# A change to a kernel

A Trainium2 kernel in raw Bass. Each change is traced through the code before it is run; then its result is given, and at the end why.

## The inputs

From the reference program:

~~~python
kernel_name = 'mk_decoder_preln_d1_seqx_r4_b667c4'
~~~

The reference program's inputs, by name, type and shape:

~~~text
x: float32 [4, 512, 256]
ctx_1024: float32 [4, 1601, 256]
L0_attn_Wz_f: float32 [256, 256]
L0_attn_bz_f: float32 [256]
L0_attn_Wh_f: float32 [256, 256]
L0_attn_bh_f: float32 [256]
L0_attn_Wz_b: float32 [256, 256]
L0_attn_bz_b: float32 [256]
L0_attn_Wh_b: float32 [256, 256]
L0_attn_bh_b: float32 [256]
L0_attn_W_out: float32 [512, 256]
L0_attn_b_out: float32 [256]
L0_xattn_Wq: float32 [256, 256]
L0_xattn_Wk: float32 [256, 256]
L0_xattn_Wv: float32 [256, 256]
L0_ffn_Wq: float32 [256, 512]
L0_ffn_bq: float32 [512]
L0_ffn_bn_gamma: float32 [64]
L0_ffn_bn_beta: float32 [64]
L0_ffn_sub_key0: float32 [32, 32]
L0_ffn_sub_key1: float32 [32, 32]
L0_ffn_expert_down: float32 [256, 256]
L0_ffn_expert_up: float32 [256, 256]
~~~

## The kernel

This version passes the check below. Parts that the changes do not touch are left out, as marked.

~~~python
import concourse.bass as bass
from concourse import mybir
from contextlib import ExitStack
F32 = mybir.dt.float32
F32R = mybir.dt.float32r
ALU = mybir.AluOpType
ACT = mybir.ActivationFunctionType
AX = mybir.AxisListType
P = 128
BATCH, SEQ, D = 4, 512, 256
TOKENS = BATCH * SEQ
TPB = SEQ // P
TILES = TOKENS // P
DC = D // P
CTX = 1601
CT = -(-CTX // P)
CLAST = CTX - (CT - 1) * P
CPAD = CTX + CTX % 2
PIECES = DC * -(-CTX // SEQ) + (CT - 1) // 2 + 1
RAW = 4
LN_EPS = BN_EPS = 1e-5
NORM_EPS = 1e-12
HEADS, QD = 8, 64
HALF = QD // 2
KEYS, TOPK, EXPERTS = 32, 4, 256
QC = HEADS * QD // P
ATT_SCALE = float(D) ** -0.5
class Stage:
    def __init__(self, nc, ctx, name):
        self.nc, self.ctx, self.name = nc, ctx, name
    def sb(self, name, shape, dt=F32):
        return self.ctx.enter_context(self.nc.sbuf_tensor(f"{self.name}_{name}", shape, dt))
    def ps(self, name, shape, dt=F32):
        return self.ctx.enter_context(self.nc.psum_tensor(f"{self.name}_{name}", shape, dt))
    def sem(self, name):
        return self.ctx.enter_context(self.nc.semaphore(f"{self.name}_{name}"))
# ... lines 37 to 51 left out
def split_products(pe, out, pairs):
    n = len(pairs)
    for i, ((lh, ll), (rh, rl)) in enumerate(pairs):
        pe.matmul(out, lh, rh, start=(i == 0), stop=False)
        pe.matmul(out, lh, rl, start=False, stop=False)
        last = pe.matmul(out, ll, rh, start=False, stop=(i == n - 1))
    return last
def rstd_head(dve, link, var, ve):
    link(dve.tensor_scalar(ve, var, LN_EPS, None, ALU.add))
def rstd_tail(dve, link, ve, root, y, t, u, rstd):
    link(dve.reciprocal(y, root))
    link(dve.tensor_tensor(t, y, y, ALU.mult))
    link(dve.scalar_tensor_tensor(out=u, in0=t, scalar=-0.5, in1=ve, op0=ALU.mult, op1=ALU.mult))
    return dve.scalar_tensor_tensor(out=rstd, in0=u, scalar=1.5, in1=y, op0=ALU.add, op1=ALU.mult)
def stage_gru(nc, keep, d):
    x_all, ident, mv2 = keep["x"], keep["ident"], keep["mv2"]
    Mh, Ml, WvTh, WvTl = keep["Mh"], keep["Ml"], keep["WvTh"], keep["WvTl"]
    q0h, q0l = keep["qT0"]
    with ExitStack() as ctx:
        st = Stage(nc, ctx, "gru")
# ... lines 72 to 81 left out
        mv1 = st.sb("mv1", [P, TILES, 2])
        stats2 = st.sb("stats2", [P, TILES, 6])
        ve, root, y0, t0, u0, rstd = (st.sb(n, [P, TILES]) for n in ("ve", "root", "y0", "t0", "u0", "rstd"))
        xn = st.sb("xn", [P, 2, TPB, D])
        xTh = st.sb("xTh", [P, 2, DC, SEQ], F32R)
        xTl = st.sb("xTl", [P, 2, DC, SEQ], F32R)
        z, c, sg, r, g = (st.sb(n, [P, 2, SEQ]) for n in ("z", "c", "sg", "r", "g"))
        hT = st.sb("hT", [P, 2, 2 * DC, SEQ])
        pT = st.ps("pT", [P, DC, SEQ])
        pP = st.ps("pP", [P, 4, SEQ])
        pO = st.ps("pO", [P, 2, 2, D])
        GATES = ("Wz_f", "Wh_f", "Wz_b", "Wh_b")
        def last_bank(t):
            return pO[:, t, 0] if t < 2 else pT[:, t - 2, 0:D]
        ld_x = [st.sem(f"ld_x{b}") for b in range(BATCH)]
        ld_w = [st.sem(f"ld_{n}") for n in GATES]
        ld_wa, ld_small, ld_wout = (st.sem(n) for n in ("ld_wa", "ld_small", "ld_wout"))
        dve_chain, ident_set, ident_ready = st.sem("dve_chain"), st.sem("ident_set"), st.sem("ident_ready")
        ve_ready, root_ready, nbias_ready = st.sem("ve_ready"), st.sem("root_ready"), st.sem("nbias_ready")
        wh_ready, wl_pool, wl_dve = st.sem("wh_ready"), st.sem("wl_pool"), st.sem("wl_dve")
        prep_mm, prep_hi, prep_lo = st.sem("prep_mm"), st.sem("prep_hi"), st.sem("prep_lo")
        xn_ready, xT_mm, xTh_ready, xTl_ready = (st.sem(n) for n in ("xn_ready", "xT_mm", "xTh_ready", "xTl_ready"))
        proj_mm, gates, relu_ready, g_ready, zg_ready, h_ready = (
            st.sem(n) for n in ("proj_mm", "gates", "relu_ready", "g_ready", "zg_ready", "h_ready"))
        ve2_ready, x0_mm, x0_high, x0_low, q0_mm, q0_high = (
            st.sem(n) for n in ("ve2_ready", "x0_mm", "x0_high", "x0_low", "q0_mm", "q0_high"))
        xb_ready, out_mm, x2_ready = st.sem("xb_ready"), st.sem("out_mm"), st.sem("x2_ready")
        ld_piece = [st.sem(f"ld_piece{n}") for n in range(RAW)]
        piece_hi, piece_lo, pad_set = st.sem("piece_hi"), st.sem("piece_lo"), st.sem("pad_set")
        pieces = context_pieces(d, keep, 0)
        FIRST = 6
        UNITS = 2 * DC
        def pieces_at(n):
            left = BATCH * UNITS - FIRST
            return range(PIECES * (n - FIRST) // left, PIECES * (n + 1 - FIRST) // left) if n >= FIRST else range(0)
        with nc.Block() as block:
# ... lines 118 to 134 left out
            def _(pool):
                pool.memset(ident[:], 0.0).then_inc(ident_set, 1)
                pool.wait_ge(ident_set, 1)
                pool.affine_select(out=ident[:], in_=ident[:], compare_op=ALU.not_equal, fill=1.0, base=0,
                                   pattern=[[-1, P]], channel_multiplier=1).then_inc(ident_ready, 1)
                for m in (0, 2):
                    pool.wait_ge(wh_ready, m + 1)
                    pool.tensor_tensor(wl[:, m], w[:, m], wh[:, m].bitcast(F32), ALU.subtract).then_inc(wl_pool, 1)
                for m in (keep["cTh"][0], keep["cTl"][0]):
                    pool.memset(m[:, :, CTX:CPAD].bitcast(F32), 0.0).then_inc(pad_set, 1)
                pool.wait_ge(pad_set, 2)
                pool.wait_ge(ld_small, 32)
                for b in range(BATCH):
                    for u in range(UNITS):
                        n = b * UNITS + u
                        for i in pieces_at(n):
                            pool.wait_ge(piece_hi, i + 1)
                            _, raw, hi, lo = pieces[i]
                            pool.tensor_tensor(lo, raw(i % RAW), hi.bitcast(F32), ALU.subtract).then_inc(piece_lo, 1)
                        pool.wait_ge(gates, 3 * n + 1)
                        pool.wait_ge(g_ready, n + 1)
                        pool.tensor_tensor(z[:, u % 2], z[:, u % 2], g[:, u % 2], ALU.mult).then_inc(zg_ready, 1)
                        if u == 1:
                            pool.wait_ge(xn_ready, b + 1)
                            xb = x_all[:, b * TPB:(b + 1) * TPB, :]
                            pool.tensor_tensor(xb, xb, bout[:].unsqueeze(1).broadcast_to([P, TPB, D]),
                                               ALU.add).then_inc(xb_ready, 1)
            @block.scalar
            def _(act):
                for m in (0, 2):
                    act.dma_start(w[:, m], d[GATES[m]].rearrange("(k p) n -> p k n", p=P)).then_inc(ld_w[m], 16)
                act.dma_start(bias[:], d["gate_bias"]).then_inc(ld_small, 16)
                act.dma_start(bout[:], d["b_out"].partition_broadcast(P)).then_inc(ld_small, 16)
                act.wait_ge(ve_ready, 1)
                act.activation(root[:, 0:TPB], ve[:, 0:TPB], ACT.Sqrt).then_inc(root_ready, 1)
                for m in range(2):
                    act.wait_ge(ld_w[m], 16)
                    act.activation(wh[:, m], w[:, m], ACT.Copy).then_inc(wh_ready, 1)
                def high(b):
                    act.wait_ge(xT_mm, b + 1)
                    if b >= 2:
                        act.wait_ge(proj_mm, 2 * UNITS * (b - 1))
                    for k in range(DC):
                        last = act.activation(xTh[:, b % 2, k], pT[:, k], ACT.Copy)
                    last.then_inc(xTh_ready, 1)
# ... lines 180 to 185 left out
                for b in range(BATCH):
                    for u in range(UNITS):
# ... lines 188 to 196 left out
                        act.activation(z[:, u % 2], zp, ACT.Sigmoid,
                                       bias=bias[:, 2 * way, ch:ch + 1]).then_inc(gates, 1)
                        act.activation(c[:, u % 2], zp, ACT.Sigmoid, scale=-1.0,
                                       bias=nbias[:, 2 * way, ch:ch + 1]).then_inc(gates, 1)
                        act.wait_ge(proj_mm, 2 * n + 2)
                        if n >= 2:
                            act.wait_ge(g_ready, n - 1)
                        act.activation(sg[:, u % 2], pP[:, (2 * n + 1) % 4], ACT.Sigmoid,
                                       bias=bias[:, 2 * way + 1, ch:ch + 1]).then_inc(gates, 1)
                        if n == 0:
                            act.wait_ge(ve_ready, 2)
                            act.activation(root[:, TPB:TILES], ve[:, TPB:TILES], ACT.Sqrt).then_inc(root_ready, 1)
                        if u == 2 and b + 1 < BATCH:
                            high(b + 1)
                        if n == UNITS - 1:
                            act.wait_ge(prep_mm, 1)
                            act.activation(Mh[:], pO[:, 0], ACT.Copy).then_inc(prep_hi, 1)
                            act.wait_ge(ld_wa, 48)
                            act.activation(WvTh[:], wvT[:], ACT.Copy).then_inc(prep_hi, 1)
                act.wait_ge(ve2_ready, 1)
                act.activation(root[:, 0:TPB], ve[:, 0:TPB], ACT.Sqrt).then_inc(root_ready, 1)
                for k in range(DC):
                    act.wait_ge(x0_mm, k + 1)
# ... lines 220 to 224 left out
            def _(dve):
                chained = [0]
                def link(ins):
                    chained[0] += 1
                    ins.then_inc(dve_chain, 1)
                    dve.wait_ge(dve_chain, chained[0])
                def moments(tiles, out, stat):
                    for t in tiles:
                        last = dve.bn_stats(stat[:, t], x_all[:, t])
                    link(last)
                    for t in tiles:
                        last = dve.bn_aggr(out[:, t], stat[:, t])
                    link(last)
                def normalise(b):
                    if b >= 2:
                        dve.wait_ge(xT_mm, b - 1)
                    for t in range(TPB):
                        i = b * TPB + t
                        last = dve.tensor_scalar(xn[:, b % 2, t], x_all[:, i], mv1[:, i, 0:1], rstd[:, i:i + 1],
                                                 ALU.subtract, ALU.mult)
                    last.then_inc(xn_ready, 1)
                def low(b):
                    dve.wait_ge(xTh_ready, b + 1)
                    if b >= 2:
                        dve.wait_ge(proj_mm, 2 * UNITS * (b - 1))
                    for k in range(DC):
                        last = dve.tensor_tensor(xTl[:, b % 2, k], pT[:, k], xTh[:, b % 2, k].bitcast(F32),
                                                 ALU.subtract)
                    last.then_inc(xTl_ready, 1)
                def weight_low(m):
                    dve.wait_ge(wh_ready, m + 1)
                    dve.tensor_tensor(wl[:, m], w[:, m], wh[:, m].bitcast(F32), ALU.subtract).then_inc(wl_dve, 1)
                def variances(n, a, e):
                    for b in range(a // TPB, e // TPB):
                        dve.wait_ge(ld_x[b], 16)
                    moments(range(a, e), mv1, stats)
                    dve.tensor_scalar(ve[:, a:e], mv1[:, a:e, 1], LN_EPS, None, ALU.add).then_inc(ve_ready, 1)
                    dve.wait_ge(ve_ready, n + 1)
                def inverse_roots(n, a, e):
                    dve.wait_ge(root_ready, n + 1)
                    link(rstd_tail(dve, link, ve[:, a:e], root[:, a:e], y0[:, a:e], t0[:, a:e], u0[:, a:e],
                                   rstd[:, a:e]))
                variances(0, 0, TPB)
                inverse_roots(0, 0, TPB)
                normalise(0)
                weight_low(1)
                low(0)
                dve.wait_ge(ld_small, 32)
                dve.tensor_scalar(nbias[:], bias[:], -1.0, None, ALU.mult).then_inc(nbias_ready, 1)
                weight_low(3)
                variances(1, TPB, TILES)
                def scan(b, u):
                    n = b * UNITS + u
                    dve.wait_ge(zg_ready, n + 1)
                    dve.wait_ge(gates, 3 * n + 2)
                    if b >= 2 and u == 0:
                        dve.wait_ge(out_mm, TPB * (b - 1))
                    keepg, add = c[:, u % 2], z[:, u % 2]
                    if u >= DC:
                        keepg, add = c[:, u % 2, ::-1], z[:, u % 2, ::-1]
                    dve.tensor_tensor_scan(hT[:, b % 2, u], keepg, add, 0.0, ALU.mult, ALU.add).then_inc(h_ready, 1)
                def residual(b):
                    dve.wait_ge(xb_ready, b + 1)
                    xb = x_all[:, b * TPB:(b + 1) * TPB, :]
                    if b < BATCH - 1:
                        for n in range(2):
                            dve.wait_ge(out_mm, TPB * b + 2 * (n + 1))
                            last = dve.tensor_tensor(xb[:, 2 * n:2 * n + 2], pO[:, n], xb[:, 2 * n:2 * n + 2], ALU.add)
                    else:
                        for t in range(TPB):
                            dve.wait_ge(out_mm, TPB * b + t + 1)
                            last = dve.tensor_tensor(xb[:, t], last_bank(t), xb[:, t], ALU.add)
                    last.then_inc(x2_ready, 1)
                    dve.wait_ge(x2_ready, b + 1)
                    if b < BATCH - 1:
                        moments(range(b * TPB, (b + 1) * TPB), mv2, stats2)
                for b in range(BATCH):
                    for u in range(UNITS):
# ... lines 303 to 305 left out
                        dve.tensor_scalar(r[:, u % 2], hp, bias[:, 2 * way + 1, ch:ch + 1], 0.0,
                                          ALU.add, ALU.max).then_inc(relu_ready, 1)
                        dve.wait_ge(relu_ready, n + 1)
                        if n >= 2:
                            dve.wait_ge(zg_ready, n - 1)
                        dve.scalar_tensor_tensor(out=g[:, u % 2], in0=sg[:, u % 2], scalar=0.5, in1=r[:, u % 2],
                                                 op0=ALU.min, op1=ALU.add).then_inc(g_ready, 1)
                        if n >= 1:
                            scan((n - 1) // UNITS, (n - 1) % UNITS)
                        if n == 0:
                            inverse_roots(1, TPB, TILES)
                            normalise(1)
                        if u == 1 and b + 2 < BATCH:
                            normalise(b + 2)
                        if u == 2 and b + 1 < BATCH:
                            low(b + 1)
                        if n == UNITS:
                            dve.wait_ge(prep_hi, 1)
                            dve.tensor_tensor(Ml[:], pO[:, 0], Mh[:].bitcast(F32), ALU.subtract).then_inc(prep_lo, 1)
                            dve.wait_ge(prep_hi, 2)
                            dve.tensor_tensor(WvTl[:], wvT[:], WvTh[:].bitcast(F32), ALU.subtract).then_inc(prep_lo, 1)
                        if u == 0 and b >= 2:
                            residual(b - 2)
                            if b == 2:
                                dve.tensor_scalar(ve[:, 0:TPB], mv2[:, 0:TPB, 1], LN_EPS, None, ALU.add)\
                                    .then_inc(ve2_ready, 1)
                    if b == BATCH - 1:
                        residual(b - 1)
                scan(BATCH - 1, UNITS - 1)
                dve.wait_ge(root_ready, 3)
                link(rstd_tail(dve, link, ve[:, 0:TPB], root[:, 0:TPB], y0[:, 0:TPB], t0[:, 0:TPB], u0[:, 0:TPB],
                               rstd[:, 0:TPB]))
                dve.wait_ge(xT_mm, BATCH - 1)
                for t in range(TPB):
                    last = dve.tensor_scalar(xn[:, 0, t], x_all[:, t], mv2[:, t, 0:1], rstd[:, t:t + 1],
                                             ALU.subtract, ALU.mult)
                last.then_inc(xn_ready, 1)
                for k in range(DC):
                    dve.wait_ge(x0_high, k + 1)
                    dve.tensor_tensor(xTl[:, 0, k], pP[:, k], xTh[:, 0, k].bitcast(F32), ALU.subtract).then_inc(x0_low, 1)
                residual(BATCH - 1)
                for k in range(DC):
# ... lines 348 to 350 left out
            def _(pe):
                def attention_weights():
                    pe.wait_ge(ld_wa, 48)
                    for ch in range(DC):
                        for k in range(DC):
                            last = pe.matmul(pO[:, 0, ch], wa[:, 0, k, ch * P:(ch + 1) * P], wa[:, 1, k],
                                             start=(k == 0), stop=(k == DC - 1))
                    last.then_inc(prep_mm, 1)
                def transposes(b):
                    pe.wait_ge(xn_ready, b + 1)
                    if b >= 1:
                        pe.wait_ge(xTl_ready, b)
                    for k in range(DC):
                        for t in range(TPB):
                            last = pe.transpose(pT[:, k, t * P:(t + 1) * P], xn[:, b % 2, t, k * P:(k + 1) * P],
                                                ident[:])
                    last.then_inc(xT_mm, 1)
                def output(b, t):
                    if t == 0:
                        pe.wait_ge(h_ready, UNITS * (b + 1))
                        if b >= 1:
                            pe.wait_ge(x2_ready, b)
                    for k in range(2 * DC):
                        last = pe.matmul(pO[:, t // 2, t % 2], hT[:, b % 2, k, t * P:(t + 1) * P], wout[:, k],
                                         start=(k == 0), stop=(k == 2 * DC - 1))
                    last.then_inc(out_mm, 1)
                def last_output(b):
                    pe.wait_ge(x2_ready, b)
                    for k in range(2 * DC):
                        if k == 2 * DC - 2:
                            pe.wait_ge(xn_ready, BATCH + 1)
                            pe.wait_ge(gates, 3 * BATCH * UNITS)
                            pe.wait_ge(relu_ready, BATCH * UNITS)
                            for c in range(DC):
                                for t in range(TPB):
                                    mm = pe.transpose(pP[:, c, t * P:(t + 1) * P], xn[:, 0, t, c * P:(c + 1) * P],
                                                      ident[:])
                                mm.then_inc(x0_mm, 1)
                        pe.wait_ge(h_ready, UNITS * b + k + 1)
                        for t in range(TPB):
# ... lines 391 to 433 left out
def stage_attention(nc, keep, d):
    x_all, ident, mv2, mv3 = keep["x"], keep["ident"], keep["mv2"], keep["mv3"]
# ... lines 436 to 438 left out
    KB = -(-CPAD // SEQ)
    RING = 3
    GROUPS = [range(i, min(i + 4, CT)) for i in range(0, CT, 4)]
    NG = len(GROUPS)
# ... lines 443 to 462 left out
    SLOTS = [at_tile(g) for g in range(TILES + 2)]
# ... lines 464 to 466 left out
    with ExitStack() as ctx:
        st = Stage(nc, ctx, "att")
        ve, root, y0, t0, u0, rstd = (st.sb(n, [P, TILES]) for n in ("ve", "root", "y0", "t0", "u0", "rstd"))
        xn = st.sb("xn", [P, TPB, D])
# ... lines 471 to 485 left out
        dve_chain, root_ready, ve_ready, xn_ready = (st.sem(n) for n in ("dve_chain", "root_ready", "ve_ready", "xn_ready"))
# ... lines 487 to 494 left out
        def pieces_at(g):
            b, q = g // TPB, -(-PIECES // TPB)
            if b + 1 >= BATCH:
                n = PIECES * (BATCH - 1) + g - TPB * (BATCH - 1)
                return range(n, min(n + 1, len(pieces)))
            return range(b * PIECES + min(q * (g % TPB), PIECES), b * PIECES + min(q * (g % TPB + 1), PIECES))
# ... lines 501 to 513 left out
        def wait_overwrite(eng, it):
            kind, a, i = it
            if kind == "X" and a >= 2:
                eng.wait_ge(bank_full, place[("Q", a - 1, DC - 1)] + 1)
            elif kind == "Q" and a >= 2:
                eng.wait_ge(score_mm, KB * TPB * (a - 1))
            elif kind == "P" and a >= 1:
                eng.wait_ge(value_mm, NG * (a - 1) + i + 1)
            elif kind == "V" and a >= 2:
                eng.wait_ge(bank_full, place[("O", a - 2, 0)] + 1)
        with nc.Block() as block:
            @block.sync
            def _(sp):
                for n, (src, raw, _, _) in enumerate(pieces):
                    if n >= RAW:
                        sp.wait_ge(piece_lo, n - RAW + 1)
                    sp.dma_start(raw(n % RAW), src).then_inc(ld_piece[n % RAW], 16)
            @block.gpsimd
            def _(pool):
                for m in (cTh[1], cTl[1]):
                    pool.memset(m[:, :, CTX:CPAD].bitcast(F32), 0.0).then_inc(pad_set, 1)
                for g in range(TILES):
                    for i in pieces_at(g):
                        pool.wait_ge(piece_hi, i + 1)
                        b = i // PIECES + 1
                        if 2 <= b < BATCH:
                            pool.wait_ge(value_mm, NG * TPB * (b - 1))
                        _, raw, hi, lo = pieces[i]
                        pool.tensor_tensor(lo, raw(i % RAW), hi.bitcast(F32), ALU.subtract).then_inc(piece_lo, 1)
            @block.scalar
            def _(act):
                act.wait_ge(ve_ready, 1)
                act.activation(root[:, TPB:], ve[:, TPB:], ACT.Sqrt).then_inc(root_ready, 1)
                def high(it):
                    n = place[it]
                    act.wait_ge(bank_full, n + 1)
                    wait_overwrite(act, it)
                    to, bank = half(it, 0, n)
                    act.activation(to, bank, ACT.Copy).then_inc(bank_high, 1)
                def values(g):
                    act.wait_ge(value_mm, NG * (g + 1))
                    act.wait_ge(rinv_ready, g + 1)
                    if g >= 2:
                        act.wait_ge(bank_full, place[("V", g - 2, 0)] + 1)
                    act.activation(val[:, g % 2], pA[:, 0:D], ACT.Copy, scale=rinv[:, g % 2:g % 2 + 1])\
                        .then_inc(val_ready, 1)
                for g in range(TILES + 2):
# ... lines 561 to 580 left out
                    if g == TILES - 1:
                        act.wait_ge(ve_ready, 2)
                        act.activation(root[:, 0:TPB], ve[:, 0:TPB], ACT.Sqrt).then_inc(root_ready, 1)
            @block.vector
            def _(dve):
                chained = [0]
                def link(ins):
                    chained[0] += 1
                    ins.then_inc(dve_chain, 1)
                    dve.wait_ge(dve_chain, chained[0])
                def inverse_roots(a, e):
                    return rstd_tail(dve, link, ve[:, a:e], root[:, a:e], y0[:, a:e], t0[:, a:e], u0[:, a:e],
                                     rstd[:, a:e])
                def normalise(b):
                    if b >= 2:
                        dve.wait_ge(bank_full, place[("X", b - 1, DC - 1)] + 1)
                    for t in range(TPB):
                        i = (b % BATCH) * TPB + t
                        mv = mv2 if b < BATCH else mv3
                        last = dve.tensor_scalar(xn[:, t], x_all[:, i], mv[:, i, 0:1], rstd[:, i:i + 1],
                                                 ALU.subtract, ALU.mult)
                    last.then_inc(xn_ready, 1)
                def low(it):
                    n = place[it]
                    dve.wait_ge(bank_high, halved[it] + 1)
                    wait_overwrite(dve, it)
                    to, bank = half(it, 1, n)
                    dve.tensor_tensor(to, bank, half(it, 0, n)[0].bitcast(F32), ALU.subtract).then_inc(bank_free, 1)
                def output(g):
                    n = place[("O", g, 0)]
                    dve.wait_ge(bank_full, n + 1)
                    dve.tensor_tensor(x_all[:, g], pR[:, n % RING, 0:D], x_all[:, g], ALU.add).then_inc(bank_free, 1)
                    dve.wait_ge(bank_free, n + 1)
                    link(dve.bn_stats(stats[:, g], x_all[:, g]))
                    dve.bn_aggr(mv3[:, g], stats[:, g]).then_inc(x3_ready, 1)
                def row_max(g):
                    h = g % 2
                    for j in range(KB):
                        dve.wait_ge(score_mm, KB * g + j + 1)
                        last = dve.tensor_reduce(mx[:, h, j:j + 1], pS[:, j * SEQ:min((j + 1) * SEQ, CTX)], AX.X, ALU.max)
                    link(last)
                    link(dve.tensor_reduce(tmax[:, h:h + 1], mx[:, h], AX.X, ALU.max))
                    dve.tensor_scalar(nmax[:, h:h + 1], tmax[:, h:h + 1], -ATT_SCALE, None, ALU.mult).then_inc(max_ready, 1)
# ... lines 624 to 628 left out
                link(last)
                dve.tensor_scalar(ve[:, TPB:], mv2[:, TPB:, 1], LN_EPS, None, ALU.add).then_inc(ve_ready, 1)
                for g in range(TILES + 2):
                    if 0 <= g - 1 < TILES:
# ... lines 633 to 644 left out
                    if g == 0:
                        dve.wait_ge(root_ready, 1)
                        link(inverse_roots(TPB, TILES))
                    if g % TPB == 0 and g // TPB + 1 < BATCH:
                        normalise(g // TPB + 1)
                    if g == TPB + 1:
                        dve.wait_ge(x3_ready, TPB)
                        dve.tensor_scalar(ve[:, 0:TPB], mv3[:, 0:TPB, 1], LN_EPS, None, ALU.add).then_inc(ve_ready, 1)
                    if g == TILES - 1:
                        dve.wait_ge(root_ready, 2)
                        link(inverse_roots(0, TPB))
                        normalise(BATCH)
            @block.tensor
            def _(pe):
# ... lines 659 to 672 left out
                def item(it):
# ... lines 674 to 691 left out
                    if kind == "X":
                        pe.wait_ge(xn_ready, a)
                        for t in range(TPB):
                            last = pe.transpose(bank[:, t * P:(t + 1) * P], xn[:, t, i * P:(i + 1) * P], ident[:])
# ... lines 696 to 721 left out
def stage_ffn(nc, keep, d):
    x_all, ident, mv3 = keep["x"], keep["ident"], keep["mv3"]
    wqh, wql = keep["wqh"], keep["wql"]
    PER = 2
    GROUPS = TILES // PER
    HALVES = 2 * HEADS
    ROW = KEYS + TOPK
    ABOVE = 8.0
    FIRSTS = EXPERTS // KEYS
    COLS = PER * P
    WEIGH, SUM = 5, 3
    PB = 3
    QS = BATCH * QC
    ES = BATCH * DC
    with ExitStack() as ctx:
        st = Stage(nc, ctx, "ffn")
# ... lines 738 to 747 left out
        ve, root, y0, t0, u0, rstd = (st.sb(n, [P, TILES]) for n in ("ve", "root", "y0", "t0", "u0", "rstd"))
        xn = st.sb("xn", [P, 2, TPB, D])
# ... lines 750 to 780 left out
        def query_bank(n):
            return pO[:, n % 4] if n % 4 < 2 else pS[:, n % 4 - 2]
        def expert_bank(m):
            return pO[:, m % 4] if m % 4 < 2 else pT[:, m % 4 - 2]
        ld_down, ld_small, ld_key, ld_up = st.sem("ld_down"), st.sem("ld_small"), st.sem("ld_key"), st.sem("ld_up")
        zeroed, pair_ready, const_ready, dve_chain = (st.sem(n) for n in ("zeroed", "pair_ready", "const_ready", "dve_chain"))
        ve_ready, root_ready, down_high, down_low = (st.sem(n) for n in ("ve_ready", "root_ready", "down_high", "down_low"))
        keyn_ready, key_mm, key_ready = st.sem("keyn_ready"), st.sem("key_mm"), st.sem("key_ready")
        xn_ready, xT_mm, xTh_ready, xTl_ready = (st.sem(n) for n in ("xn_ready", "xT_mm", "xTh_ready", "xTl_ready"))
# ... lines 790 to 800 left out
        ADD = WEIGH + 2
        POOL_ADDS = TILES - WEIGH
        FIRST_POOL, FIRST_ACT = 2, 4
        LEFT = TILES - WEIGH + 1
        LASTS = TILES - PER
        SHARE = 5
        def wait_query(eng, n, chunks):
            if n < FIRST_POOL:
                eng.wait_ge(q_ready_dve, QC * n + chunks)
            elif n < FIRST_ACT:
                eng.wait_ge(q_ready_pool, QC * (n - FIRST_POOL) + chunks)
            else:
                eng.wait_ge(q_ready_act, QC * (n - FIRST_ACT) + chunks)
        def outer(eng, i, a, b):
            n, t = i // PER, i % PER
            shape = [P, b - a, FIRSTS, KEYS]
            return eng.tensor_tensor(prod[:, i % PB, a:b].rearrange("p h (i j) -> p h i j", j=KEYS),
                                     first[:, n % 2, t, a:b].unsqueeze(3).broadcast_to(shape),
                                     second[:, n % 2, t, a:b].unsqueeze(2).broadcast_to(shape), ALU.mult)
        with nc.Block() as block:
            @block.sync
            def _(sp):
# ... lines 823 to 832 left out
                for i in range(TILES):
                    sp.wait_ge(y_ready, i + 1)
                    sp.dma_start(o[i], x_all[:, i]).then_inc(stored, 16)
                sp.wait_ge(stored, 16 * TILES)
            @block.gpsimd
            def _(pool):
# ... lines 839 to 856 left out
                def add_output(i):
                    pool.wait_ge(out_read, i + 1)
                    pool.tensor_tensor(x_all[:, i], y[:, i % 2], x_all[:, i], ALU.add).then_inc(y_ready, 1)
                for i in range(TILES):
                    n, t = i // PER, i % PER
# ... lines 862 to 878 left out
            def _(act):
                act.wait_ge(ve_ready, 1)
                act.activation(root[:, TPB:], ve[:, TPB:], ACT.Sqrt).then_inc(root_ready, 1)
                def high(b):
                    act.wait_ge(xT_mm, b)
                    for k in range(DC):
                        last = act.activation(xTs[b][0][:, k], pT[:, k], ACT.Copy)
                    last.then_inc(xTh_ready, 1)
                act.wait_ge(ld_small, 32)
                for b in range(BATCH):
# ... lines 889 to 895 left out
                    if b == 0:
                        act.wait_ge(ve_ready, 2)
                        act.activation(kroot[:], k2[:], ACT.Sqrt).then_inc(root_ready, 1)
                        act.wait_ge(ld_down, 16)
                        act.activation(dnh[:], down[:], ACT.Copy).then_inc(down_high, 1)
                act.wait_ge(ve_ready, 3)
                act.activation(broot[:], bve[:], ACT.Sqrt).then_inc(root_ready, 1)
                def normed(n):
                    for c in range(QC):
                        q = qT[:, c, n * COLS:(n + 1) * COLS]
                        act.activation(q, q, ACT.Identity, scale=bn[:, 0:1], bias=bn[:, 1:2])\
                            .then_inc(q_ready_act, 1)
                def squared(n):
                    if n >= 1:
                        act.wait_ge(norm_mm, n)
                    for c in range(QC):
                        wait_query(act, n, c + 1)
                        last = act.activation(sq[:, c], qT[:, c, n * COLS:(n + 1) * COLS], ACT.Square)
                    last.then_inc(sq_ready, 1)
                def norm_root(n):
                    act.wait_ge(n2_ready, n + 1)
                    act.activation(nroot[:, n % 2], n2[:, n % 2], ACT.Sqrt).then_inc(nroot_ready, 1)
                def exponentials(i):
                    n, t = i // PER, i % PER
                    act.wait_ge(s_ready, i + 1)
                    if n >= 2:
                        act.wait_ge(weights_ready, n - 1)
                    act.activation(e[:, n % 2, t], s[:, n % 2, t, :, 0:KEYS], ACT.Exp).then_inc(e_ready, 1)
                def read_output(i):
                    act.wait_ge(out_mm, i + 1)
                    if i >= 2:
                        act.wait_ge(y_ready, i - 1)
                    act.activation(y[:, i % 2], pO[:, i % 2, 0:D], ACT.Copy).then_inc(out_read, 1)
# ... lines 929 to 956 left out
            def _(dve):
                chained = [0]
                def note(ins):
                    ins.then_inc(dve_chain, 1)
                    chained[0] += 1
                    return chained[0]
                def need(count):
                    dve.wait_ge(dve_chain, count)
                def link(ins):
                    need(note(ins))
                def normalise(b):
                    if b >= 3:
                        dve.wait_ge(xT_mm, b - 2)
                    for t in range(TPB):
                        i = b * TPB + t
                        last = dve.tensor_scalar(xn[:, b % 2, t], x_all[:, i], mv3[:, i, 0:1], rstd[:, i:i + 1],
                                                 ALU.subtract, ALU.mult)
                    last.then_inc(xn_ready, 1)
                def low(b):
                    dve.wait_ge(xTh_ready, b)
                    for k in range(DC):
                        last = dve.tensor_tensor(xTs[b][1][:, k], pT[:, k], xTs[b][0][:, k].bitcast(F32), ALU.subtract)
                    last.then_inc(xTl_ready, 1)
                dve.tensor_scalar(ve[:, TPB:], mv3[:, TPB:, 1], LN_EPS, None, ALU.add).then_inc(ve_ready, 1)
                dve.wait_ge(root_ready, 1)
                link(rstd_tail(dve, link, ve[:, TPB:], root[:, TPB:], y0[:, TPB:], t0[:, TPB:], u0[:, TPB:], rstd[:, TPB:]))
                normalise(1)
                dve.wait_ge(ld_key, 64)
                link(dve.tensor_tensor(keysq[:], key[:], key[:], ALU.mult))
                link(dve.tensor_reduce(ku[:], keysq[:], AX.X, ALU.add))
                dve.tensor_scalar(k2[:], ku[:], NORM_EPS ** 2, None, ALU.max).then_inc(ve_ready, 1)
                for b in range(BATCH):
                    for j in range(QC):
# ... lines 990 to 996 left out
                    if b == 0:
                        dve.wait_ge(ve_ready, 2)
                        dve.wait_ge(root_ready, 2)
                        link(rstd_tail(dve, link, k2[:], kroot[:], ky[:], kt[:], ku[:], kinv[:]))
                        dve.tensor_scalar(keyn[:], key[:], kinv[:], None, ALU.mult).then_inc(keyn_ready, 1)
                        dve.wait_ge(down_high, 1)
                        dve.tensor_tensor(dnl[:], down[:], dnh[:].bitcast(F32), ALU.subtract).then_inc(down_low, 1)
                    if b == 1:
                        dve.wait_ge(key_mm, 1)
# ... lines 1006 to 1011 left out
                link(dve.tensor_tensor(diff[:], mv[:, 0:1], pB[:, 0:1], ALU.subtract))
                dve.tensor_scalar(bve[:], diff[:], diff[:], avg[:, 1:2], ALU.mult, ALU.add).then_inc(ve_ready, 1)
                dve.wait_ge(ve_ready, 3)
                dve.wait_ge(root_ready, 3)
                link(rstd_tail(dve, link, bve[:], broot[:], by[:], bt[:], bu[:], brstd[:]))
                link(dve.tensor_tensor(bn[:, 0:1], affine[:, 0:1], brstd[:], ALU.mult))
                dve.tensor_scalar(bn[:, 1:2], bn[:, 0:1], nmean[:], affine[:, 1:2], ALU.mult, ALU.add).then_inc(bn_ready, 1)
                dve.wait_ge(bn_ready, 1)
                def normed(n):
                    for c in range(QC):
                        q = qT[:, c, n * COLS:(n + 1) * COLS]
                        dve.tensor_scalar(q, q, bn[:, 0:1], bn[:, 1:2], ALU.mult, ALU.add).then_inc(q_ready_dve, 1)
                def squares(n):
                    dve.wait_ge(norm_mm, n + 1)
                    dve.tensor_scalar(n2[:, n % 2], pN[:, 0:PER * HALVES], NORM_EPS ** 2, None, ALU.max)\
                        .then_inc(n2_ready, 1)
# ... lines 1028 to 1102 left out
                def shared_products(i):
                    n, t = i // PER, i % PER
                    dve.wait_ge(weights_ready, n + 1)
                    dve.wait_ge(weight_mm, i - PB + 1)
                    a = note(outer(dve, i, 0, 1))
                    outer(dve, i, 1, SHARE)
                    last = prod[:, i % PB, 0, EXPERTS - 1:EXPERTS]
                    need(a)
                    dve.tensor_tensor(last, last, clamped[:, n % 2, t:t + 1], ALU.add).then_inc(prod_done, 1)
                def weigh(i):
                    dve.wait_ge(weight_mm, i + 1)
                    if i >= 2:
                        dve.wait_ge(out_mm, i - 1)
                    dve.tensor_tensor(hT[:, i % 2], pW[:, i % 2, 0:DC * P].rearrange("p (c n) -> p c n", n=P),
                                      gT[:, :, i * P:(i + 1) * P], ALU.mult).then_inc(h_ready, 1)
                def output(i):
                    dve.wait_ge(out_mm, i + 1)
                    dve.wait_ge(y_ready, i)
                    dve.tensor_tensor(x_all[:, i], pO[:, i % 2, 0:D], x_all[:, i], ALU.add).then_inc(y_ready, 1)
                norms_at, picked_at = [], []
                normed(0)
# ... lines 1124 to 1145 left out
            def _(pe):
                def transposes(b):
                    pe.wait_ge(xn_ready, b)
                    if b >= 2:
                        pe.wait_ge(xTl_ready, b - 1)
                    for k in range(DC):
                        for t in range(TPB):
                            last = pe.transpose(pT[:, k, t * P:(t + 1) * P], xn[:, b % 2, t, k * P:(k + 1) * P],
                                                ident[:])
                    last.then_inc(xT_mm, 1)
                def expert_product(m):
                    b, c = m // DC, m % DC
                    if m < 2:
                        pe.wait_ge(query_read, QS - 3 + m)
                    elif m < 4:
                        pe.wait_ge(xTl_ready, BATCH - 1)
                    else:
                        pe.wait_ge(gelu_ready, m - 3)
                    split_products(pe, expert_bank(m), [
                        ((dnh[:, k, c * P:(c + 1) * P], dnl[:, k, c * P:(c + 1) * P]), (xTs[b][0][:, k], xTs[b][1][:, k]))
                        for k in range(DC)]).then_inc(expert_mm, 1)
                def norms(n):
                    pe.wait_ge(sq_ready, n + 1)
                    if n >= 1:
                        pe.wait_ge(n2_ready, n)
                    for t in range(PER):
                        for c in range(QC):
                            a = t * HALVES + 4 * c
                            last = pe.matmul(pN[:, a:a + 4], sq[:, c, t * P:(t + 1) * P], group_of[:], start=True, stop=True)
                    last.then_inc(norm_mm, 1)
                def scores(i):
                    wait_query(pe, i // PER, QC)
                    if i >= 2:
                        pe.wait_ge(s_ready, i - 1)
                    for c in range(QC):
                        last = pe.matmul(pS[:, i % 2, c * P:(c + 1) * P], qT[:, c, i * P:(i + 1) * P], keyT[:],
                                         start=True, stop=True)
                    last.then_inc(score_mm, 1)
                def sum_heads(i):
                    if i >= 2:
                        pe.wait_ge(h_ready, i - 1)
                    pe.wait_ge(prod_done, 2 * (i + 1))
                    for c in range(DC):
                        for h in range(HEADS):
                            last = pe.matmul(pW[:, i % 2, c * P:(c + 1) * P], prod[:, i % PB, h, c * P:(c + 1) * P],
                                             ident[:], start=(h == 0), stop=(h == HEADS - 1))
                    last.then_inc(weight_mm, 1)
                def mix(i):
                    pe.wait_ge(h_ready, i + 1)
                    if i >= 2:
                        if i - 2 < POOL_ADDS:
                            pe.wait_ge(out_read, i - 1)
                        else:
                            pe.wait_ge(y_ready, i - 1)
                    for c in range(DC):
                        last = pe.matmul(pO[:, i % 2, 0:D], hT[:, i % 2, c], up[:, c], start=(c == 0), stop=(c == DC - 1))
                    last.then_inc(out_mm, 1)
# ... lines 1203 to 1257 left out
        st = Stage(nc, ctx, "keep")
# ... lines 1259 to 1269 left out
            def halves(i):
                for n in ("cTh", "cTl"):
                    keep.setdefault(n, []).append(att.sb(f"{n}{i}", [P, DC, CPAD], F32R))
                for n in ("cNh", "cNl"):
                    keep.setdefault(n, []).append(att.sb(f"{n}{i}", [P, CT, D], F32R))
# ... lines 1275 to 1285 left out
def dump(nc, x_all, out):
    with ExitStack() as c:
        s = c.enter_context(nc.semaphore("dumped"))
        with nc.Block() as block:
            @block.sync
            def _(sp):
                sp.dma_start(out.rearrange("b (t p) d -> p (b t) d", p=P), x_all[:]).then_inc(s, 16)
                sp.wait_ge(s, 16)
def layout(np, i):
    def by_feature(v):
        return v.reshape(-1, P).T
# ... lines 1297 to 1307 left out
def kernel(**inputs):
    import numpy as np
    import concourse.bacc as bacc
    from concourse.bass_utils import run_bass_kernel_spmd
    nc = bacc.Bacc("TRN2", target_bir_lowering=False, num_devices=1)
    arrays = layout(np, {n: np.asarray(v) for n, v in inputs.items()})
    d = {n: nc.dram_tensor(f"in_{n}", v.shape, mybir.dt.from_np(v.dtype), kind="ExternalInput").ap()
         for n, v in arrays.items()}
    d["out"] = nc.dram_tensor("out", (BATCH, SEQ, D), F32, kind="ExternalOutput").ap()
    program(nc, d)
    r = run_bass_kernel_spmd(nc, [{f"in_{n}": v for n, v in arrays.items()}], core_ids=[0])
    return r.results[0]["out"]
~~~

## The check

Each version is built for the chip and then run in the instruction-level simulator with its race detector on. The run must end, and the outputs must be finite and agree with the reference within bounds. A version can fail by a data race, a semaphore race, a deadlock, NaN or inf, wrong values, a read of memory that it has not written, or a refusal by the build. The simulator fills memory that was never written with NaN and refuses most reads of bytes that still belong to an earlier tile. The race detector takes semaphore waits and drains, with what follows from them, as order. Queue order serves between TensorE's matmuls and transposes, except in the row-tile case below; on another engine it does not order a compute instruction's write after an earlier compute instruction's read, whatever the distance. It also counts as data races, when nothing orders them, two engines on one PSUM bank and 32-partition quadrant, reads included; two matmuls from different row tiles of one tiling mode into one bank and quadrant; and two Pool instructions in which different Q7 cores both read or both write the same 16 partitions, the cores being counted from each operand's start partition. A wait on an engine's compute instruction covers its earlier compute instructions. Most reads of SBUF or PSUM bytes last written under another tensor's name are refused, padding included.

## Change 1, to the kernel above

~~~diff
--- before.py
+++ after.py
@@ -90,6 +90,7 @@
         pT = st.ps("pT", [P, DC, SEQ])
         pP = st.ps("pP", [P, 4, SEQ])
         pO = st.ps("pO", [P, 2, 2, D])
+        LATER = ((0, TPB, 2 * TPB), (2, 2 * TPB, TILES))
         GATES = ("Wz_f", "Wh_f", "Wz_b", "Wh_b")
         def last_bank(t):
             return pO[:, t, 0] if t < 2 else pT[:, t - 2, 0:D]
@@ -98,6 +99,7 @@
         ld_wa, ld_small, ld_wout = (st.sem(n) for n in ("ld_wa", "ld_small", "ld_wout"))
         dve_chain, ident_set, ident_ready = st.sem("dve_chain"), st.sem("ident_set"), st.sem("ident_ready")
         ve_ready, root_ready, nbias_ready = st.sem("ve_ready"), st.sem("root_ready"), st.sem("nbias_ready")
+        rstd_ready, xn_pool = st.sem("rstd_ready"), st.sem("xn_pool")
         wh_ready, wl_pool, wl_dve = st.sem("wh_ready"), st.sem("wl_pool"), st.sem("wl_dve")
         prep_mm, prep_hi, prep_lo = st.sem("prep_mm"), st.sem("prep_hi"), st.sem("prep_lo")
         xn_ready, xT_mm, xTh_ready, xTl_ready = (st.sem(n) for n in ("xn_ready", "xT_mm", "xTh_ready", "xTl_ready"))
@@ -144,6 +146,16 @@
                     pool.memset(m[:, :, CTX:CPAD].bitcast(F32), 0.0).then_inc(pad_set, 1)
                 pool.wait_ge(pad_set, 2)
                 pool.wait_ge(ld_small, 32)
+                def normalise(b):
+                    pool.wait_ge(rstd_ready, min(b, 2) + 1)
+                    if b >= 2:
+                        pool.wait_ge(xT_mm, b - 1)
+                    for t in range(TPB):
+                        i = b * TPB + t
+                        last = pool.tensor_scalar(xn[:, b % 2, t], x_all[:, i], mv1[:, i, 0:1], rstd[:, i:i + 1],
+                                                  ALU.subtract, ALU.mult)
+                    last.then_inc(xn_pool, 1)
+                normalise(1)
                 for b in range(BATCH):
                     for u in range(UNITS):
                         n = b * UNITS + u
@@ -154,8 +166,13 @@
                         pool.wait_ge(gates, 3 * n + 1)
                         pool.wait_ge(g_ready, n + 1)
                         pool.tensor_tensor(z[:, u % 2], z[:, u % 2], g[:, u % 2], ALU.mult).then_inc(zg_ready, 1)
+                        if u == 1 and b + 2 < BATCH:
+                            normalise(b + 2)
                         if u == 1:
-                            pool.wait_ge(xn_ready, b + 1)
+                            if b == 0:
+                                pool.wait_ge(xn_ready, 1)
+                            else:
+                                pool.wait_ge(xn_pool, b)
                             xb = x_all[:, b * TPB:(b + 1) * TPB, :]
                             pool.tensor_tensor(xb, xb, bout[:].unsqueeze(1).broadcast_to([P, TPB, D]),
                                                ALU.add).then_inc(xb_ready, 1)
@@ -203,9 +220,10 @@
                             act.wait_ge(g_ready, n - 1)
                         act.activation(sg[:, u % 2], pP[:, (2 * n + 1) % 4], ACT.Sigmoid,
                                        bias=bias[:, 2 * way + 1, ch:ch + 1]).then_inc(gates, 1)
-                        if n == 0:
-                            act.wait_ge(ve_ready, 2)
-                            act.activation(root[:, TPB:TILES], ve[:, TPB:TILES], ACT.Sqrt).then_inc(root_ready, 1)
+                        for m, (unit, a, e) in enumerate(LATER):
+                            if n == unit:
+                                act.wait_ge(ve_ready, m + 2)
+                                act.activation(root[:, a:e], ve[:, a:e], ACT.Sqrt).then_inc(root_ready, 1)
                         if u == 2 and b + 1 < BATCH:
                             high(b + 1)
                         if n == UNITS - 1:
@@ -235,12 +253,9 @@
                     for t in tiles:
                         last = dve.bn_aggr(out[:, t], stat[:, t])
                     link(last)
-                def normalise(b):
-                    if b >= 2:
-                        dve.wait_ge(xT_mm, b - 1)
+                def normalise_first():
                     for t in range(TPB):
-                        i = b * TPB + t
-                        last = dve.tensor_scalar(xn[:, b % 2, t], x_all[:, i], mv1[:, i, 0:1], rstd[:, i:i + 1],
+                        last = dve.tensor_scalar(xn[:, 0, t], x_all[:, t], mv1[:, t, 0:1], rstd[:, t:t + 1],
                                                  ALU.subtract, ALU.mult)
                     last.then_inc(xn_ready, 1)
                 def low(b):
@@ -262,17 +277,18 @@
                     dve.wait_ge(ve_ready, n + 1)
                 def inverse_roots(n, a, e):
                     dve.wait_ge(root_ready, n + 1)
-                    link(rstd_tail(dve, link, ve[:, a:e], root[:, a:e], y0[:, a:e], t0[:, a:e], u0[:, a:e],
-                                   rstd[:, a:e]))
+                    rstd_tail(dve, link, ve[:, a:e], root[:, a:e], y0[:, a:e], t0[:, a:e], u0[:, a:e],
+                              rstd[:, a:e]).then_inc(rstd_ready, 1)
                 variances(0, 0, TPB)
                 inverse_roots(0, 0, TPB)
-                normalise(0)
+                dve.wait_ge(rstd_ready, 1)
+                normalise_first()
                 weight_low(1)
                 low(0)
                 dve.wait_ge(ld_small, 32)
                 dve.tensor_scalar(nbias[:], bias[:], -1.0, None, ALU.mult).then_inc(nbias_ready, 1)
                 weight_low(3)
-                variances(1, TPB, TILES)
+                variances(1, *LATER[0][1:])
                 def scan(b, u):
                     n = b * UNITS + u
                     dve.wait_ge(zg_ready, n + 1)
@@ -312,11 +328,11 @@
                                                  op0=ALU.min, op1=ALU.add).then_inc(g_ready, 1)
                         if n >= 1:
                             scan((n - 1) // UNITS, (n - 1) % UNITS)
-                        if n == 0:
-                            inverse_roots(1, TPB, TILES)
-                            normalise(1)
-                        if u == 1 and b + 2 < BATCH:
-                            normalise(b + 2)
+                        for m, (unit, a, e) in enumerate(LATER):
+                            if n == unit - 1 and m >= 1:
+                                variances(m + 1, a, e)
+                            if n == unit + m:
+                                inverse_roots(m + 1, a, e)
                         if u == 2 and b + 1 < BATCH:
                             low(b + 1)
                         if n == UNITS:
@@ -332,7 +348,7 @@
                     if b == BATCH - 1:
                         residual(b - 1)
                 scan(BATCH - 1, UNITS - 1)
-                dve.wait_ge(root_ready, 3)
+                dve.wait_ge(root_ready, len(LATER) + 2)
                 link(rstd_tail(dve, link, ve[:, 0:TPB], root[:, 0:TPB], y0[:, 0:TPB], t0[:, 0:TPB], u0[:, 0:TPB],
                                rstd[:, 0:TPB]))
                 dve.wait_ge(xT_mm, BATCH - 1)
@@ -357,8 +373,10 @@
                                              start=(k == 0), stop=(k == DC - 1))
                     last.then_inc(prep_mm, 1)
                 def transposes(b):
-                    pe.wait_ge(xn_ready, b + 1)
-                    if b >= 1:
+                    if b == 0:
+                        pe.wait_ge(xn_ready, 1)
+                    else:
+                        pe.wait_ge(xn_pool, b)
                         pe.wait_ge(xTl_ready, b)
                     for k in range(DC):
                         for t in range(TPB):
@@ -378,7 +396,7 @@
                     pe.wait_ge(x2_ready, b)
                     for k in range(2 * DC):
                         if k == 2 * DC - 2:
-                            pe.wait_ge(xn_ready, BATCH + 1)
+                            pe.wait_ge(xn_ready, 2)
                             pe.wait_ge(gates, 3 * BATCH * UNITS)
                             pe.wait_ge(relu_ready, BATCH * UNITS)
                             for c in range(DC):
~~~

### Trace

1. The diff, hunk by hunk.
- `LATER = ((0, TPB, 2 * TPB), (2, 2 * TPB, TILES))`: with TPB=4 and TILES=16 this is ((0,4,8),(2,8,16)).
- Two new semaphores, `rstd_ready` and `xn_pool`.
- Pool gains `normalise(b)`, which writes `xn[:, b % 2]` from `x_all`, `mv1` and `rstd`. `normalise(1)` stands before its loop, and `normalise(b + 2)` comes after the gate product at u==1. The wait before the bias add now uses `xn_ready` 1 or `xn_pool` b.
- ACT: the single root of `root[:, TPB:TILES]` becomes two, at n=0 and n=2, on `ve_ready` 2 and 3.
- DVE: `normalise` shrinks to `normalise_first`, and `inverse_roots` increments `rstd_ready` instead of `dve_chain`. Variances are split, and the LATER loop sits after `scan`.
- DVE tail: `root_ready` wait 3 becomes len(LATER)+2 = 4.
- PE: `transposes(b)` waits on `xn_ready` 1 or `xn_pool` b; `last_output` waits on `xn_ready` 2.

2. Constants: DC = 256/128 = 2, UNITS = 2*DC = 4, BATCH = 4, FIRST = 6. So n = 4b+u, and `pieces_at(n)` is empty for n below 6. No context piece enters the first trips on Pool.

3. Are the new Pool instructions legal? `pool.tensor_scalar(xn[:, b % 2, t], x_all[:, i], mv1[:, i, 0:1], rstd[:, i:i + 1], ...)` names only `st.sb` tensors or the SBUF-kept `x_all`. There is no PSUM operand, which the Trainium skill's PSUM page forbids to GpSimd. All are F32, and both pointer scalars share a dtype. Every operand starts at partition 0 over 128 partitions, so each core keeps to its own 16.

4. Who writes what Pool first reads? `normalise(1)` waits `rstd_ready` 2 and reads tiles 4..7. `variances(1, 4, 8)` waits `ld_x[1]`, writes `mv1[:, 4:8]`, and links its moments. `inverse_roots(1, 4, 8)` then writes `rstd[:, 4:8]` and increments `rstd_ready`. DVE's wait on `ld_x[1]` precedes that increment, so Pool's reads of `x_all` follow too. `xn[:, 1]` has no earlier user in this stage. Nothing is loose here.

5. First trip, n=0. Does Pool's wait before its loop block DVE? DVE performs `variances(0)`, making `ve_ready` 1; ACT makes `root_ready` 1; DVE makes `rstd_ready` 1, waits for it, and `normalise_first` makes `xn_ready` 1. `variances(1, 4, 8)` raises `ve_ready` to 2 before the loop. ACT at n=0 finds unit 0, m=0, waits `ve_ready` 2, and gives `root_ready` 2. DVE at n=0 writes r and g and makes `g_ready` 1. It skips `scan`, since n>=1 is false, and meets `n == unit + m` with 0 == 0. `inverse_roots(1, 4, 8)` waits `root_ready` 2 and gives `rstd_ready` 2. Pool is released, makes `xn_pool` 1, then does the n=0 product: `zg_ready` 1. ACT and DVE do not need `zg_ready` on the printed n=0 lines, so the loop opens.

6. Trip n=1. DVE makes `g_ready` 2 and calls `scan(0, 0)`, which waits `zg_ready` 1: met. In the LATER loop, m=0 needs n == 0: no. For m=1, `n == unit - 1` is 1 == 1, so `variances(2, 8, 16)` runs, waiting `ld_x[2]` and `ld_x[3]`, and gives `ve_ready` 3. `n == unit + m` would be 1 == 3: no. `rstd_ready` stays 2.

7. Pool in trip n=1: waits `gates` 4 and `g_ready` 2, multiplies, `zg_ready` 2. Then `if u == 1 and b + 2 < BATCH` holds with b=0, so `normalise(2)` runs: `pool.wait_ge(rstd_ready, min(b, 2) + 1)` asks for 3. Pool's queue stops here until DVE's third `inverse_roots` finishes. The n=2 product, which would give `zg_ready` 3, comes later in Pool's program.

8. Can DVE reach that third `inverse_roots`? At n=2, g waits `zg_ready` n-1 = 1, and `scan(0, 1)` waits `zg_ready` 2: both met. `n == unit + m` for m=1 is 2 == 3: no. `low(1)` waits `xTh_ready` 2, from ACT `high(1)`, from PE `transposes(1)`, which needs `xn_pool` 1 (present) and `xTl_ready` 1 (from `low(0)`). ACT at n=2 gives `root_ready` 3 after `ve_ready` 3. So the roots are ready, and nothing printed holds trip 2.

9. Trip n=3 on DVE, in code order. g waits `zg_ready` 2: met. Then `if n >= 1: scan((n - 1) // UNITS, (n - 1) % UNITS)` is `scan(0, 2)`, whose first line is `dve.wait_ge(zg_ready, n + 1)` with inner n=2, so 3. Only after it comes the loop with `if n == unit + m: inverse_roots(m + 1, a, e)`, true for m=1. DVE therefore waits for `zg_ready` 3 before it can raise `rstd_ready` to 3. Pool waits for `rstd_ready` 3 before it can raise `zg_ready` to 3.

10. Could another increment open the ring? `rstd_ready` is a new name; its only increments are in DVE's `inverse_roots`, called for 0, 1 and 2. `zg_ready` is raised in Pool's product, once per n, and the uses of it in DVE are waits. The left-out ACT lines 188 to 196 cannot supply `rstd_ready`, as the diff does not add it there; if they stopped ACT earlier, the run would still not end. The ring holds whatever the timing.

11. Remaining counts. The tail's `root_ready` 4 matches roots 0, 1, 2 and the final one. `xn_ready` now counts 1 from `normalise_first` and 1 from the final loop, which agrees with `last_output`. `xn_pool` would reach 3, matching `transposes(3)`. These balance, but they lie beyond the stop.

12. Does anything else fail before the stop? Pool's bias add at b=0 sits behind `normalise(2)`, so no `x_all` write is reached. ACT's roots and DVE's variances for different ranges use disjoint columns of `ve`, a root follows its own range's variances through `ve_ready`, and each `rstd_ready` increment follows linked instructions on one engine. `rstd_ready`, `ve_ready` and `xn_pool` are each raised by one engine. No earlier race, bad operand or unwritten read appears in the printed lines.

13. Weighing: the ring between Pool's `normalise(2)` at n=1 and DVE's `scan(0, 2)` at n=3 is met on every schedule, and early. The forecast is that Pool and DVE stand waiting for each other and the run does not end.

Verdict before the run: it deadlocks (chance of passing: 3 in 100).

### Result

The version deadlocked.

~~~text
DeadlockException: Deadlock detected!
simulate(): machine quiescent with 7 timeline(s) still parked — deadlock:
  Core 0: DVE waits for PL, PL waits for DVE.
  Core 0: DVE is stuck at I-502 (EventSemaphore, just before kernel.py:301): gru_zg_ready (Sem133) is 2 and must be >= 3. PL I-124 (TensorTensor, kernel.py:168) would add 1, but comes 7 instructions after I-115, where PL is stuck; 13 more instructions would add to it.
  Core 0: PL is stuck at I-115 (EventSemaphore, just before kernel.py:155): gru_rstd_ready (Sem117) is 2 and must be >= 3. DVE I-511 (TensorScalarPtr, kernel.py:65) would add 1, but comes 5 instructions after I-502, where DVE is stuck.
  Core 0: ACT is stuck at I-264 (Activation, kernel.py:214): gru_h_ready (Sem134) is 2 and must be >= 3. DVE I-503 (TensorScalarPtr, kernel.py:301) would add 1, but comes 1 instruction after I-502, where DVE is stuck; 13 more instructions would add to it.
  Core 0: SP is stuck at I-67 (DMACopy, kernel.py:135): gru_piece_lo (Sem149) is 0 and must be >= 1. PL I-143 (TensorTensor, kernel.py:165) would add 1, but comes 20 instructions after I-115, where PL is stuck; 14 more instructions would add to it.
  Core 0: PE is stuck at I-825 (EventSemaphore, just before kernel.py:55): gru_prep_lo (Sem124) is 0 and must be >= 1. DVE I-521 (TensorTensor, kernel.py:340) would add 1, but comes 11 instructions after I-502, where DVE is stuck; 1 more instruction would add to it.
~~~

## Trying a fix

Steps 9 and 10 of the trace found this ring: DVE I-502 is `scan(0, 2)` needing `gru_zg_ready` 3, Pool I-115 is `normalise(2)` needing `gru_rstd_ready` 3. The `+ m` delays the third `inverse_roots` past that scan; it must run at n=2.

~~~diff
--- before.py
+++ after.py
@@ -332,5 +332,5 @@
                             if n == unit - 1 and m >= 1:
                                 variances(m + 1, a, e)
-                            if n == unit + m:
+                            if n == unit:
                                 inverse_roots(m + 1, a, e)
                         if u == 2 and b + 1 < BATCH:
~~~

At n=2 DVE needs only `zg_ready` 2, which Pool gives before `normalise(2)`. ACT issues the root at n=2 right after `sg`, with `ve_ready` 3 given at n=1, so `root_ready` 3 arrives and `rstd_ready` 3 releases Pool. The m=0 call stays at n=0 and all counts stay. `low(1)` now follows the roots, and they do not depend on it. The left-out PE order and the later `normalise(3)`, hidden until now, are the remaining risks; neither looks large. Chance of passing: 89 in 100.

The patched version passed the check.

The run confirms that `normalise(2)` is released and that the order after it holds in the simulator; it was not run on a chip. The patch cures the fault. It gives up the trip between ACT's root at n=2 and DVE's use of it. The cause's "it must run at n=2" is too strong: calling `inverse_roots` in trip n=3 before `scan(0, 2)` would also break the ring.

## Why change 1 failed

Each engine runs its own stream in order, so two waits form a ring when each precedes the increment that the other needs. The rule comes from the code and the message. Before the change, DVE both finished the roots and normalised, so no wait for the later tiles' `rstd` stood in Pool's stream ahead of the n=2 product. A chip should hang too: the Trainium skill's page on debugging hangs names unsatisfiable semaphore waits as a usual cause.

The trace in hindsight. The forecast before the run was right. Steps 7 and 9 decided it and hold, and the result bears out step 10's answer that no other increment opens the ring.

Step 11's balance of the counts lay beyond the stop; the patched version, which keeps those counts, ran to its end.

To carry over. When work moves from one engine to another inside a software-pipelined loop, write both engines' orders from the trip where the new wait is met to the trip of the increment that it needs, and check that this increment does not stand, directly or through a third engine, behind a wait on something the consumer issues after its own new wait.
